# A change to a kernel

A Trainium2 kernel in raw Bass for eight cores. Each change is traced through the code before it is run; then its result is given, and at the end why.

## The inputs

From the reference program:

~~~python
kernel_name = 'mk_prb_d1_jaxref_2048_055cc4'
def setup_inputs(seed: int = 0):
    np.random.seed(seed)
    _w = jnp.asarray
    def _L0_attn_setup():
        import jax, jax.numpy as jnp
        import numpy as np
        B, T, D = (2, 2048, 2048)
        HQ, HKV = (32, 8)
        HD = D // HQ
        G = HQ // HKV
        ROPE_BASE = 10000.0
        def _rope(q, k):
            t, d = (q.shape[2], q.shape[3])
            inv_freq = 1.0 / ROPE_BASE ** (jnp.arange(0, d, 2, dtype=jnp.float32) / d)
            ang = jnp.arange(t, dtype=jnp.float32)[:, None] * inv_freq[None, :]
            cos = jnp.concatenate([jnp.cos(ang), jnp.cos(ang)], axis=-1)[None, None]
            sin = jnp.concatenate([jnp.sin(ang), jnp.sin(ang)], axis=-1)[None, None]
            def rot_half(x):
                x1, x2 = jnp.split(x, 2, axis=-1)
                return jnp.concatenate([-x2, x1], axis=-1)
            return (q * cos + rot_half(q) * sin, k * cos + rot_half(k) * sin)
        key = jax.random.key(seed)
        ks = jax.random.split(key, 5)
        s = 0.02
        x = jax.random.normal(ks[0], (B, T, D), dtype=jnp.float32)
        Wq = jax.random.normal(ks[1], (D, D), dtype=jnp.float32) * s
        Wk = jax.random.normal(ks[2], (HKV * HD, D), dtype=jnp.float32) * s
        Wv = jax.random.normal(ks[3], (HKV * HD, D), dtype=jnp.float32) * s
        Wo = jax.random.normal(ks[4], (D, D), dtype=jnp.float32) * s
        return {'x': x, 'Wq': Wq, 'bq': jnp.zeros((D,), jnp.float32), 'Wk': Wk, 'bk': jnp.zeros((HKV * HD,), jnp.float32), 'Wv': Wv, 'bv': jnp.zeros((HKV * HD,), jnp.float32), 'Wo': Wo, 'bo': jnp.zeros((D,), jnp.float32)}
    _L0_attn_in = _L0_attn_setup()
    def _L0_ffn_setup():
        import jax, jax.numpy as jnp
        import numpy as np
        DIM_IN = 2048
        DIM_HIDDEN = 8192
        key = jax.random.key(seed)
        k_x, k_g, k_u, k_d = jax.random.split(key, 4)
        s_in = 1.0 / np.sqrt(DIM_IN)
        s_hid = 1.0 / np.sqrt(DIM_HIDDEN)
        x = jax.random.normal(k_x, (4, 2048, DIM_IN), dtype=jnp.float32)
        w_gate = jax.random.uniform(k_g, (DIM_HIDDEN, DIM_IN), jnp.float32, -s_in, s_in)
        w_up = jax.random.uniform(k_u, (DIM_HIDDEN, DIM_IN), jnp.float32, -s_in, s_in)
        w_down = jax.random.uniform(k_d, (DIM_IN, DIM_HIDDEN), jnp.float32, -s_hid, s_hid)
        return {'x': x, 'w_gate': w_gate, 'w_up': w_up, 'w_down': w_down}
    _L0_ffn_in = _L0_ffn_setup()
    _d = {
        "L0_attn_x": _L0_attn_in["x"],
        "L0_attn_Wq": _L0_attn_in["Wq"],
        "L0_attn_bq": _L0_attn_in["bq"],
        "L0_attn_Wk": _L0_attn_in["Wk"],
        "L0_attn_bk": _L0_attn_in["bk"],
        "L0_attn_Wv": _L0_attn_in["Wv"],
        "L0_attn_bv": _L0_attn_in["bv"],
        "L0_attn_Wo": _L0_attn_in["Wo"],
        "L0_attn_bo": _L0_attn_in["bo"],
        "L0_ffn_w_gate": _L0_ffn_in["w_gate"],
        "L0_ffn_w_up": _L0_ffn_in["w_up"],
        "L0_ffn_w_down": _L0_ffn_in["w_down"],
    }
    _x0 = _d["L0_attn_x"]
    _d["L0_attn_x"] = jax.random.normal(jax.random.fold_in(jax.random.key(seed), 1), (2, 4096, 2048), dtype=_x0.dtype)
    del _x0
    return _d
~~~

## The kernel

This version passes the check below.

~~~python
import numpy as np
import ml_dtypes
from contextlib import ExitStack
import concourse.bass as bass
import concourse.mybir as mybir
import concourse.bass_utils as _bass_utils
from concourse.bass_utils import run_bass_kernel_spmd
_orig_run_command = _bass_utils.run_command
def _run_command_ldwopt(cmd, *a, **kw):
    if isinstance(cmd, list):
        cmd = ["--enable-ldw-opt=true" if c == "--enable-ldw-opt=false" else c
               for c in cmd]
    return _orig_run_command(cmd, *a, **kw)
_bass_utils.run_command = _run_command_ldwopt
F32 = mybir.dt.float32
BF16 = mybir.dt.bfloat16
AF = mybir.ActivationFunctionType
ALU = mybir.AluOpType
AX = mybir.AxisListType
B, T, D = 2, 4096, 2048
HQ, HKV, HD = 32, 8, 64
DH = 8192
NCORES = 8
TOK = 1024
TW = 512
NTT = 8
NOWN0 = 6
NTILE = 32
NDC = D // 128
NKC = (HKV * HD) // 128
NQC = D // 128
NHC = DH // 128
NPAIR = 16
EPS = 1e-5
PBLK = 4096 + 32 * 128
NBATCH = NPAIR * 2 * 16
RING = 6
G0 = 8
NFRONT = 3
NPT = 4
SPLIT = 6
def _q_perm():
    perm = []
    for j in range(16):
        p, i = j // 4, j % 4
        for h in (8 * p + i, 8 * p + 4 + i):
            perm.extend(range(64 * h, 64 * h + 64))
    return np.array(perm)
def _hid_plan():
    place, resident, spilled = {}, [], []
    for hc in range(NHC):
        q, r = hc // 16, hc % 16
        if q == 0 and r < G0:
            place[hc] = ("g0", hc)
            resident.append(hc)
        elif q > 0 and r >= 8:
            place[hc] = ("kv", 8 * (q - 1) + r - 8)
            resident.append(hc)
        else:
            spilled.append(hc)
    for n, hc in enumerate(spilled):
        place[hc] = ("xn", n) if n < 16 else ("kv", 24 + n - 16) if n < 24 else ("cp", n - 24)
    return place, resident, spilled
PLACE, RESIDENT, SPILLED = _hid_plan()
DOWN_ORDER = RESIDENT + SPILLED
NSPILL = len(SPILLED)
RLG = 4
def _weight_tiles():
    tiles = [("wq", oc, 0) for oc in range(NQC)]
    for hc in range(NHC):
        tiles += [("wg", hc, 0), ("wu", hc, 0)]
    first = len(tiles)
    tiles += [("wd", oc, q) for oc in range(NFRONT) for q in range(2)]
    tiles += [("wo", oc, 0) for oc in range(NFRONT)]
    tiles += [("wd", oc, q) for oc in range(NFRONT) for q in range(2, 4)]
    for oc in range(NFRONT, NQC):
        tiles += [("wo", oc, 0)] + [("wd", oc, q) for q in range(4)]
    return tiles, first
TILES, FIRST_C = _weight_tiles()
C_BANKS = [0, 2, 6, 4]
def _on_pe(b, u):
    return u == 1 and b % 2 == 1 and b % 16 != 1
def _adds(b):
    per = [1 if c == 0 else 2 - _on_pe(c, 1) for c in range(16)]
    return sum(per) * (b // 16) + sum(per[:b % 16 + 1])
_NC_CACHE = {}
def build_nc():
    if "nc" in _NC_CACHE:
        return _NC_CACHE["nc"]
    nc = bass.Bass("TRN2", target_bir_lowering=False)
    es = ExitStack()
    dr = {}
    def din(name, shape):
        dr[name] = nc.dram_tensor(name, list(shape), F32, kind="ExternalInput").ap()
    din("x_n", (NTILE, 128, D))
    din("cos_t", (NTT, 128, TW))
    din("sin_t", (NTT, 128, TW))
    din("wq_t", (NQC, 128, NDC * 128))
    din("wk_t", (NKC, 128, NDC * 128))
    din("wv_t", (128, NDC * TW))
    din("wg_t", (NHC, 128, NDC * 128))
    din("wu_t", (NHC, 128, NDC * 128))
    din("wd_t", (NQC, 4, 128, 16 * 128))
    din("wo_t", (NQC, 128, NQC * 128))
    din("rot_t", (128, 128))
    din("idn_t", (128, 128))
    din("bq_t", (128, NQC))
    din("bk_t", (128, NKC))
    din("bo_t", (128, NQC))
    din("bv_t", (128, 512))
    din("xr_t", (NQC, 128, TOK))
    out_t = nc.dram_tensor("out_t", [NQC, 128, TOK], F32, kind="ExternalOutput").ap()
    spill = nc.dram_tensor("spill", [NSPILL, 128, TOK], BF16).ap()
    sb = lambda n, s, d: es.enter_context(nc.sbuf_tensor(n, list(s), d))
    kv = sb("kv", (128, 4 * PBLK), BF16)
    qa = sb("qa", (128, NQC * TOK), BF16)
    xn = sb("xn", (128, 2 * NDC * TW), BF16)
    ring = sb("ring", (128, RING * 2048), BF16)
    ones_bf = sb("ones_bf", (128, 128), BF16)
    rot_sb = sb("rot_sb", (128, 128), BF16)
    idn_sb = sb("idn_sb", (128, 128), BF16)
    bv_sb = sb("bv_sb", (128, 512), BF16)
    bq_sb = sb("bq_sb", (128, NQC), F32)
    bk_sb = sb("bk_sb", (128, NKC), F32)
    bo_sb = sb("bo_sb", (128, NQC), F32)
    eps_sb = sb("eps_sb", (128, 1), F32)
    negb_sb = sb("negb_sb", (128, 1), F32)
    ncol = sb("ncol", (128, 64), F32)
    sc1 = sb("sc1", (128, 8), F32)
    st_sb = sb("st_sb", (128, 2 * 24), F32)
    mv_sb = sb("mv_sb", (128, 4 * 2), F32)
    rs_sb = sb("rs_sb", (128, 4), F32)
    nm_sb = sb("nm_sb", (128, 4), F32)
    wk_sb = qa[:, 0:4 * 2048]
    wv_sb = qa[:, 4 * 2048:8 * 2048]
    esA = ExitStack()
    sbA = lambda n, s, d: esA.enter_context(nc.sbuf_tensor(n, list(s), d))
    xs = sbA("xs", (128, 2 * D), F32)
    xb = sbA("xb", (128, 2 * D), BF16)
    cs0 = sbA("cs0", (128, 2 * TW), F32)
    ev_sb = sbA("ev_sb", (128, 2 * TW), BF16)
    sq_sb = sbA("sq_sb", (128, TW), BF16)
    t1_sb = sbA("t1_sb", (128, TW), F32)
    t2_sb = sbA("t2_sb", (128, TW), F32)
    cs1 = xs[:, 0:2 * TW]
    esA.close()
    g0_sb = sb("g0_sb", (128, G0 * TOK), BF16)
    esB = ExitStack()
    sbB = lambda n, s, d: esB.enter_context(nc.sbuf_tensor(n, list(s), d))
    ptab = sbB("ptab", (128, NPT * 2048), BF16)
    th_sb = sbB("th_sb", (128, TW), F32)
    s2_sb = sbB("s2_sb", (128, TW), F32)
    gst = sbB("gst", (128, 2 * TOK), BF16)
    avs = sbB("avs", (128, TW), F32)
    rec = sbB("rec", (128, TW), F32)
    acc = sbB("acc", (128, 2 * TW), F32)
    dhi = sbB("dhi", (128, 2 * TW), BF16)
    dlo = sbB("dlo", (128, 2 * TW), BF16)
    esB.close()
    esC = ExitStack()
    sbC = lambda n, s, d: esC.enter_context(nc.sbuf_tensor(n, list(s), d))
    cp_sb = sbC("cp_sb", (128, 8 * TOK), BF16)
    xr_sb = sbC("xr_sb", (128, 2 * TOK), F32)
    out_sb = sbC("out_sb", (128, 2 * TOK), F32)
    esC.close()
    ps = es.enter_context(nc.psum_tensor("ps", [128, 4096], F32))
    bank = lambda n: ps[:, 512 * n:512 * (n + 1)]
    def kt(p):
        return kv[:, PBLK * p:PBLK * p + 4096]
    def vpair(p, c):
        o = PBLK * p + 4096 + 128 * c
        return kv[:, o:o + 128]
    def gslot(hc):
        kind, n = PLACE[hc]
        if kind == "g0":
            return g0_sb[:, TOK * n:TOK * (n + 1)]
        if kind == "xn":
            return xn[:, TOK * n:TOK * (n + 1)]
        if kind == "cp":
            return cp_sb[:, TOK * n:TOK * (n + 1)]
        o = PBLK * (n // 8) + TOK * (n % 8)
        return kv[:, o:o + TOK]
    def wslot(i):
        return ring[:, 2048 * (i % RING):2048 * (i % RING + 1)]
    sem_es = ExitStack()
    sem = lambda n: sem_es.enter_context(nc.semaphore(n))
    d_cst = sem("d_cst")
    d_cf = sem("d_cf")
    d_wv = sem("d_wv")
    d_wk = [sem(f"d_wk{i}") for i in range(NKC)]
    d_xs = [sem("d_xs0"), sem("d_xs1")]
    d_cs = [sem("d_cs0"), sem("d_cs1")]
    d_w = [sem(f"d_w{i}") for i in range(RING)]
    d_sp = [sem("d_sp0"), sem("d_sp1")]
    d_rl = [sem(f"d_rl{i}") for i in range((NSPILL + RLG - 1) // RLG)]
    d_xr = [sem("d_xr0"), sem("d_xr1")]
    d_out = [sem(f"d_out{i}") for i in range(4)]
    pe_t, pe_p, pe_rot, pe_nm, pe_v = sem("pe_t"), sem("pe_p"), sem("pe_rot"), sem("pe_nm"), sem("pe_v")
    pe_s, pe_av, pe_g, pe_u = sem("pe_s"), sem("pe_av"), sem("pe_g"), sem("pe_u")
    pe_c, pe_o = sem("pe_c"), sem("pe_o")
    ac_ln, ac_rs, ac_xn, ac_te = sem("ac_ln"), sem("ac_rs"), sem("ac_xn"), sem("ac_te")
    ac_ev, ac_sq, ac_v, ac_bl, ac_be = sem("ac_ev"), sem("ac_sq"), sem("ac_v"), sem("ac_bl"), sem("ac_be")
    ac_exp, ac_th = sem("ac_exp"), sem("ac_th")
    ve_init, ve_bn, ve_mv, ve_nm = sem("ve_init"), sem("ve_bn"), sem("ve_mv"), sem("ve_nm")
    ve_r1, ve_r2, ve_r3, ve_red = sem("ve_r1"), sem("ve_r2"), sem("ve_r3"), sem("ve_red")
    ve_b, ve_nb = sem("ve_b"), sem("ve_nb")
    ve_s2, ve_gt, ve_dr, ve_rec, ve_at, ve_o = (sem("ve_s2"), sem("ve_gt"), sem("ve_dr"), sem("ve_rec"),
                                                sem("ve_at"), sem("ve_o"))
    ve_ad, ve_hi, ve_lo, pe_den = sem("ve_ad"), sem("ve_hi"), sem("ve_lo"), sem("pe_den")
    NPROJ = NTT * NKC + 2 * NQC
    NCHAIN = 2 * NHC
    def tensor_body(t):
        def transp(n, g):
            if g == 0:
                t.wait_ge(ac_xn, n + 1)
            if n > 0 or g > 0:
                t.wait_ge(ac_te, 2 * n + g)
            for dc in range(8):
                o = D * (n % 2) + 128 * (8 * g + dc)
                mm = t.matmul(ps[:, 3072 + 128 * dc:3072 + 128 * (dc + 1)], xb[:, o:o + 128], idn_sb[:, :],
                              start=(dc % 4 == 0), stop=(dc % 4 == 3), skip_group_check=True)
            mm.then_inc(pe_t, 1)
        def proj(pi, w, half):
            if pi >= 2:
                t.wait_ge(ac_sq, pi - 1)
            for dc in range(NDC):
                mm = t.matmul(bank(pi % 2), w[:, 128 * dc:128 * (dc + 1)],
                              xn[:, 8192 * half + TW * dc:8192 * half + TW * (dc + 1)],
                              start=(dc == 0), stop=(dc == NDC - 1))
            mm.then_inc(pe_p, 1)
        def rotate(pi):
            t.wait_ge(ac_ev, pi + 1)
            if pi > 0:
                t.wait_ge(ve_r2, pi)
            t.matmul(bank(2), rot_sb[:, :], ev_sb[:, TW * (pi % 2):TW * (pi % 2 + 1)],
                     start=True, stop=True).then_inc(pe_rot, 1)
            t.wait_ge(ac_sq, pi + 1)
            if pi > 0:
                t.wait_ge(ve_red, pi)
            t.matmul(bank(3), ones_bf[:, :], sq_sb[:, :], start=True, stop=True).then_inc(pe_nm, 1)
        t.wait_ge(ve_init, 3)
        t.wait_ge(d_cst, 16 * 3)
        for n in range(4):
            transp(n, 0)
            transp(n, 1)
        for tt in range(NTT):
            half = tt % 2
            t.wait_ge(ac_te, 8 * (tt + 1))
            for s in range(4):
                i = 4 * tt + s
                n = i + 4
                if tt == 0:
                    t.wait_ge(d_wk[s], 16)
                proj(i, wk_sb[:, 2048 * s:2048 * (s + 1)], half)
                if n < NTILE:
                    transp(n, 0)
                if i == 0:
                    t.wait_ge(d_wv, 16)
                if i >= 2:
                    t.wait_ge(ac_v, i - 1)
                for dc in range(NDC):
                    o = 8192 * half + TW * dc + 128 * s
                    t.matmul(bank(4 + i % 2), xn[:, o:o + 128], wv_sb[:, TW * dc:TW * (dc + 1)],
                             start=(dc == 0), stop=False)
                t.matmul(bank(4 + i % 2), ones_bf[:, :], bv_sb[:, :], start=False, stop=True).then_inc(pe_v, 1)
                if n < NTILE:
                    transp(n, 1)
                rotate(i)
        for oc in range(NQC):
            t.wait_ge(d_w[oc % RING], 16 * (oc // RING + 1))
            for th in range(2):
                pi = 32 + 2 * oc + th
                proj(pi, wslot(oc), th)
                if pi > 32:
                    rotate(pi - 1)
        rotate(NPROJ - 1)
        def scores(b):
            j, h, cc = b // 32, (b // 16) % 2, b % 16
            for u in range(2):
                c = 2 * cc + u
                if b > 0:
                    t.wait_ge(ac_exp, 2 * (b - 1) + u + 1)
                for hh in range(2):
                    r = 64 * hh
                    mm = t.matmul(bank(2 * u + hh), kt(j // 4)[r:r + 64, 128 * c:128 * (c + 1)],
                                  qa[r:r + 64, TOK * j + TW * h:TOK * j + TW * (h + 1)], start=True, stop=True)
                mm.then_inc(pe_s, 1)
        def values(b):
            j, cc = b // 32, b % 16
            if cc == 0 and b > 0:
                t.wait_ge(ve_dr, b // 16)
            t.wait_ge(ac_exp, 2 * b + 2)
            for u in range(2):
                vv = vpair(j // 4, 2 * cc + u)
                o = 2048 * (b % NPT) + 1024 * u
                first, last = cc == 0 and u == 0, cc == 15 and u == 1
                for hh in range(2):
                    r = 64 * hh
                    mm = t.matmul(bank(4)[r:r + 64, :], vv[:, r:r + 64], ptab[:, o + TW * hh:o + TW * (hh + 1)],
                                  start=first, stop=last, tile_position=(0, r), skip_group_check=True)
                if _on_pe(b, u):
                    if cc == 3 and b > 16:
                        t.wait_ge(ve_rec, b // 16)
                    for hh in range(2):
                        r = 64 * hh
                        mm = t.matmul(bank(5)[r:r + 64, :], ones_bf[:, 0:64],
                                      ptab[:, o + TW * hh:o + TW * (hh + 1)],
                                      start=cc == 3, stop=False, tile_position=(0, r), skip_group_check=True)
            mm.then_inc(pe_av, 1)
        def denominators(m):
            t.wait_ge(ve_hi, m + 1)
            t.wait_ge(ve_lo, m + 1)
            for part in (dhi, dlo):
                for hh in range(2):
                    r = 64 * hh
                    mm = t.matmul(bank(5)[r:r + 64, :], ones_bf[:, 0:64], part[:, TW * hh:TW * (hh + 1)],
                                  start=False, stop=part is dlo, tile_position=(0, r), skip_group_check=True)
            mm.then_inc(pe_den, 1)
        def ffn_in(x, lo, hi):
            k, up = x // 2, x % 2
            hc, th = k // 2, k % 2
            wi = NQC + 2 * hc + up
            if lo == 0:
                t.wait_ge(d_w[wi % RING], 16 * (wi // RING + 1))
                if k > 0:
                    t.wait_ge(ve_gt if up else ve_s2, k)
            for dc in range(lo, hi):
                mm = t.matmul(bank(6 + up), wslot(wi)[:, 128 * dc:128 * (dc + 1)],
                              xn[:, 8192 * th + TW * dc:8192 * th + TW * (dc + 1)],
                              start=(dc == 0), stop=(dc == NDC - 1))
            if hi == NDC:
                mm.then_inc(pe_u if up else pe_g, 1)
        t.wait_ge(ac_te, 2 * NTILE)
        t.wait_ge(ac_sq, NPROJ)
        t.wait_ge(ac_v, NTILE)
        t.wait_ge(ve_r3, NPROJ)
        t.wait_ge(ve_red, NPROJ)
        for b in range(0, NBATCH, 2):
            scores(b)
            if b % 16 == 2 and b > 2:
                denominators(b // 16 - 1)
            if b > 0:
                values(b - 2)
                values(b - 1)
            ffn_in(b // 2, 0, SPLIT)
            scores(b + 1)
            ffn_in(b // 2, SPLIT, NDC)
        t.wait_ge(ac_exp, 2 * NBATCH)
        values(NBATCH - 2)
        values(NBATCH - 1)
        done = [0] * NQC
        for x in range(FIRST_C, len(TILES)):
            name, oc, q = TILES[x]
            b0 = C_BANKS[oc % 4]
            t.wait_ge(d_w[x % RING], 16 * (x // RING + 1))
            if done[oc] == 0:
                if oc == 2:
                    t.wait_ge(ve_gt, NCHAIN)
                    t.wait_ge(ve_s2, NCHAIN)
                if oc == 3:
                    t.wait_ge(ve_dr, 2 * NPAIR)
                    t.wait_ge(ve_rec, 2 * NPAIR)
                if oc >= 4:
                    t.wait_ge(ve_o, 2 * (oc - 3))
            if name == "wo" and oc == 0:
                t.wait_ge(ve_at, 2 * NPAIR)
            if name == "wd" and oc == 0 and q == 0:
                t.wait_ge(ve_gt, NCHAIN)
            for e in range(16):
                if name == "wd":
                    hc = DOWN_ORDER[16 * q + e]
                    src = gslot(hc)
                    if oc == 0 and hc in SPILLED and SPILLED.index(hc) % RLG == 0:
                        grp = SPILLED.index(hc) // RLG
                        t.wait_ge(d_rl[grp], 16 * min(RLG, NSPILL - RLG * grp))
                else:
                    src = qa[:, TOK * e:TOK * (e + 1)]
                done[oc] += 1
                for th in range(2):
                    mm = t.matmul(bank(b0 + th), wslot(x)[:, 128 * e:128 * (e + 1)], src[:, TW * th:TW * (th + 1)],
                                  start=(done[oc] == 1), stop=(done[oc] == 80))
                    if done[oc] == 80:
                        mm.then_inc(pe_o, 1)
            if done[oc] < 80:
                mm.then_inc(pe_c, 1)
            if x == FIRST_C:
                denominators(2 * NPAIR - 1)
    def vector_body(v):
        v.memset(ones_bf[:, :], 1.0).then_inc(ve_init, 1)
        v.memset(eps_sb[:, :], EPS).then_inc(ve_init, 1)
        v.memset(ncol[:, :], 0.0).then_inc(ve_init, 1)
        def stats(n):
            v.wait_ge(d_xs[n % 2], 16 * (n // 2 + 1))
            if n >= 2:
                v.wait_ge(ve_mv, n - 1)
            for e in range(4):
                v.bn_stats(st_sb[:, 24 * (n % 2) + 6 * e:24 * (n % 2) + 6 * (e + 1)],
                           xs[:, D * (n % 2) + TW * e:D * (n % 2) + TW * (e + 1)]).then_inc(ve_bn, 1)
            v.wait_ge(ve_bn, 4 * (n + 1))
            if n >= 4:
                v.wait_ge(ve_nm, n - 3)
            v.bn_aggr(mv_sb[:, 2 * (n % 4):2 * (n % 4) + 2],
                      st_sb[:, 24 * (n % 2):24 * (n % 2 + 1)]).then_inc(ve_mv, 1)
        def shift(n):
            v.wait_ge(ac_rs, n + 1)
            v.wait_ge(ve_mv, n + 1)
            if n >= 4:
                v.wait_ge(ac_xn, n - 3)
            v.scalar_tensor_tensor(nm_sb[:, n % 4:n % 4 + 1], mv_sb[:, 2 * (n % 4):2 * (n % 4) + 1], -1.0,
                                   rs_sb[:, n % 4:n % 4 + 1], ALU.mult, ALU.mult).then_inc(ve_nm, 1)
        def rope_cos(pi, cs, need):
            v.wait_ge(d_cs[cs], need)
            v.wait_ge(ac_ev, pi + 1)
            if pi > 0:
                v.wait_ge(ve_r3, pi)
            tab = cs0 if cs == 0 else cs1
            v.tensor_tensor(t1_sb[:, :], ev_sb[:, TW * (pi % 2):TW * (pi % 2 + 1)], tab[:, 0:TW],
                            ALU.mult).then_inc(ve_r1, 1)
        def rope_rest(pi, cs, dst):
            tab = cs0 if cs == 0 else cs1
            v.wait_ge(pe_rot, pi + 1)
            v.tensor_tensor(t2_sb[:, :], bank(2), tab[:, TW:2 * TW], ALU.mult).then_inc(ve_r2, 1)
            v.wait_ge(ve_r1, pi + 1)
            v.wait_ge(ve_r2, pi + 1)
            v.tensor_tensor(dst, t1_sb[:, :], t2_sb[:, :], ALU.add).then_inc(ve_r3, 1)
            v.wait_ge(pe_nm, pi + 1)
            v.tensor_reduce(ncol[:, pi:pi + 1], bank(3), AX.X, ALU.max).then_inc(ve_red, 1)
        stats(0)
        stats(1)
        shift(0)
        stats(2)
        shift(1)
        stats(3)
        shift(2)
        stats(4)
        shift(3)
        stats(5)
        shift(4)
        shift(5)
        for i in range(NTILE):
            tt, oc = i // 4, i % 4
            cs, need = (1, 32) if tt == 7 else (0, 32 * (tt + 1))
            rope_cos(i, cs, need)
            if i + 6 < NTILE:
                stats(i + 6)
            rope_rest(i, cs, kt(oc)[:, TW * tt:TW * (tt + 1)])
            if i + 6 < NTILE:
                shift(i + 6)
        for pi in range(32, NPROJ):
            oc, th = (pi - 32) // 2, pi % 2
            need = 32 if th == 1 else 32 * 7
            rope_cos(pi, th, need)
            rope_rest(pi, th, qa[:, TOK * oc + TW * th:TOK * oc + TW * (th + 1)])
        v.wait_ge(ve_red, NPROJ)
        v.tensor_reduce(sc1[:, 0:1], ncol[:, 32:64], AX.X, ALU.max).then_inc(ve_b, 1)
        v.tensor_reduce(sc1[:, 1:2], ncol[:, 0:32], AX.X, ALU.max).then_inc(ve_b, 1)
        v.wait_ge(ve_b, 2)
        v.tensor_tensor(sc1[:, 2:3], sc1[:, 0:1], sc1[:, 1:2], ALU.mult).then_inc(ve_b, 1)
        v.wait_ge(ac_be, 1)
        v.tensor_scalar_mul(negb_sb[:, :], sc1[:, 4:5], -0.125).then_inc(ve_nb, 1)
        def gate(k):
            v.wait_ge(ac_th, k + 1)
            if k > 0:
                v.wait_ge(ve_gt, k)
            v.scalar_tensor_tensor(s2_sb[:, :], th_sb[:, :], 1.0, bank(6), ALU.add, ALU.mult).then_inc(ve_s2, 1)
        def gated(k):
            hc, th = k // 2, k % 2
            v.wait_ge(pe_u, k + 1)
            v.wait_ge(ve_s2, k + 1)
            if hc in SPILLED:
                n = SPILLED.index(hc)
                if n >= 2 and th == 0:
                    v.wait_ge(d_sp[n % 2], 16 * (n // 2))
                dst = gst[:, TOK * (n % 2) + TW * th:TOK * (n % 2) + TW * (th + 1)]
            else:
                if hc % 16 == 8 and hc > 8:
                    v.wait_ge(pe_av, 128 * (hc // 16))
                dst = gslot(hc)[:, TW * th:TW * (th + 1)]
            v.scalar_tensor_tensor(dst, s2_sb[:, :], 0.5, bank(7), ALU.mult, ALU.mult).then_inc(ve_gt, 1)
        def add(b):
            n = _adds(b - 1) if b > 0 else 0
            for u in range(2):
                o = 2048 * (b % NPT) + 1024 * u
                if _on_pe(b, u) or (b % 16 == 0 and u == 0):
                    continue
                v.wait_ge(ac_exp, 2 * b + u + 1)
                if n > 0:
                    v.wait_ge(ve_ad, n)
                if b % 16 == 0:
                    if b > 0:
                        v.wait_ge(ve_lo, b // 16)
                    before = ptab[:, o - 1024:o]
                else:
                    before = acc[:, :]
                v.tensor_tensor(acc[:, :], before, ptab[:, o:o + 1024], ALU.add).then_inc(ve_ad, 1)
                n += 1
        def halves(m):
            v.wait_ge(ve_ad, _adds(16 * m + 15))
            if m > 0:
                v.wait_ge(pe_den, m)
            v.tensor_copy(dhi[:, :], acc[:, :]).then_inc(ve_hi, 1)
            v.wait_ge(ve_hi, m + 1)
            v.tensor_tensor(dlo[:, :], acc[:, :], dhi[:, :], ALU.subtract).then_inc(ve_lo, 1)
        def drain(m):
            v.wait_ge(pe_av, 16 * (m + 1))
            if m > 0:
                v.wait_ge(ve_at, m)
            v.tensor_copy(avs[:, :], bank(4)).then_inc(ve_dr, 1)
        def normal(m):
            j, h = m // 2, m % 2
            v.wait_ge(pe_den, m + 1)
            if m > 0:
                v.wait_ge(ve_at, m)
            v.reciprocal(rec[:, :], bank(5)).then_inc(ve_rec, 1)
            v.wait_ge(ve_rec, m + 1)
            v.wait_ge(ve_dr, m + 1)
            v.tensor_tensor(qa[:, TOK * j + TW * h:TOK * j + TW * (h + 1)], avs[:, :], rec[:, :],
                            ALU.mult).then_inc(ve_at, 1)
        for b in range(0, NBATCH, 2):
            x, m = b // 2, b // 16 - 1
            if x % 2 == 1:
                gate(x // 2)
            elif x > 0:
                gated(x // 2 - 1)
            if b % 16 == 0 and b > 0:
                halves(m)
                drain(m)
            if b % 16 == 2 and b > 16:
                normal(m)
            add(b)
            add(b + 1)
        gated(NCHAIN - 1)
        halves(2 * NPAIR - 1)
        drain(2 * NPAIR - 1)
        normal(2 * NPAIR - 1)
        for oc in range(NQC):
            par = oc % 2
            for th in range(2):
                v.wait_ge(pe_o, 2 * oc + th + 1)
                v.wait_ge(d_xr[par], 16 * (oc // 2 + 1))
                if oc >= 2:
                    v.wait_ge(d_out[2 * par + th], 16 * (oc // 2))
                o = TOK * par + TW * th
                v.scalar_tensor_tensor(out_sb[:, o:o + TW], bank(C_BANKS[oc % 4] + th), bo_sb[:, oc:oc + 1],
                                       xr_sb[:, o:o + TW], ALU.add, ALU.add).then_inc(ve_o, 1)
    def scalar_body(s):
        s.wait_ge(ve_init, 3)
        s.wait_ge(d_cf, 16 * 3)
        def rstd(n):
            s.wait_ge(ve_mv, n + 1)
            if n >= 4:
                s.wait_ge(ve_nm, n - 3)
                s.wait_ge(ac_xn, n - 3)
            s.activation(rs_sb[:, n % 4:n % 4 + 1], mv_sb[:, 2 * (n % 4) + 1:2 * (n % 4) + 2], AF.Ln,
                         bias=eps_sb[:, :]).then_inc(ac_ln, 1)
            s.wait_ge(ac_ln, n + 1)
            s.activation(rs_sb[:, n % 4:n % 4 + 1], rs_sb[:, n % 4:n % 4 + 1], AF.Exp, scale=-0.5).then_inc(ac_rs, 1)
        def norm(n):
            s.wait_ge(ve_nm, n + 1)
            if n >= 2:
                s.wait_ge(pe_t, 2 * (n - 1))
            s.activation(xb[:, D * (n % 2):D * (n % 2 + 1)], xs[:, D * (n % 2):D * (n % 2 + 1)], AF.Identity,
                         bias=nm_sb[:, n % 4:n % 4 + 1], scale=rs_sb[:, n % 4:n % 4 + 1]).then_inc(ac_xn, 1)
        def turned(n, g):
            half, sub = (n // 4) % 2, n % 4
            s.wait_ge(pe_t, 2 * n + g + 1)
            dst = xn[:, 8192 * half + 4096 * g:8192 * half + 4096 * (g + 1)].rearrange("q (c w) -> q c w", c=8)
            src = ps[:, 3072:4096].rearrange("q (c w) -> q c w", c=8)
            s.copy(dst[:, :, 128 * sub:128 * (sub + 1)], src).then_inc(ac_te, 1)
        def evict(pi, b_ap):
            s.wait_ge(pe_p, pi + 1)
            if pi >= 2:
                s.wait_ge(pe_rot, pi - 1)
                s.wait_ge(ve_r1, pi - 1)
            s.activation(ev_sb[:, TW * (pi % 2):TW * (pi % 2 + 1)], bank(pi % 2), AF.Identity,
                         bias=b_ap).then_inc(ac_ev, 1)
            if pi > 0:
                s.wait_ge(pe_nm, pi)
            s.activation(sq_sb[:, :], bank(pi % 2), AF.Square, bias=b_ap).then_inc(ac_sq, 1)
        rstd(0)
        for n in range(4):
            rstd(n + 1)
            norm(n)
            turned(n, 0)
            turned(n, 1)
        rstd(5)
        norm(4)
        for i in range(NTILE):
            n = i + 4
            evict(i, bk_sb[:, i % 4:i % 4 + 1])
            if n < NTILE:
                turned(n, 0)
            if n + 1 < NTILE:
                norm(n + 1)
            s.wait_ge(pe_v, i + 1)
            dst = kv[:, :].rearrange("q (p e) -> q p e", p=4)[:, :, 4096 + 128 * i:4096 + 128 * (i + 1)]
            s.copy(dst, bank(4 + i % 2).rearrange("q (p e) -> q p e", p=4)).then_inc(ac_v, 1)
            if n < NTILE:
                turned(n, 1)
            if n + 2 < NTILE:
                rstd(n + 2)
        for pi in range(32, NPROJ):
            oc = (pi - 32) // 2
            evict(pi, bq_sb[:, oc:oc + 1])
        s.wait_ge(ve_b, 3)
        s.activation(sc1[:, 3:4], sc1[:, 2:3], AF.Ln).then_inc(ac_bl, 1)
        s.wait_ge(ac_bl, 1)
        s.activation(sc1[:, 4:5], sc1[:, 3:4], AF.Exp, scale=0.5).then_inc(ac_be, 1)
        s.wait_ge(ve_nb, 1)
        for b in range(NBATCH):
            for u in range(2):
                s.wait_ge(pe_s, 2 * b + u + 1)
                if b >= NPT:
                    s.wait_ge(pe_av, b - NPT + 1)
                    s.wait_ge(ve_ad, _adds(b - NPT))
                o = 2048 * (b % NPT) + 1024 * u
                s.activation(ptab[:, o:o + 1024], ps[:, 1024 * u:1024 * (u + 1)], AF.Exp,
                             bias=negb_sb[:, :], scale=0.125).then_inc(ac_exp, 1)
            if b % 4 == 1:
                k = b // 4
                s.wait_ge(pe_g, k + 1)
                if k > 0:
                    s.wait_ge(ve_s2, k)
                s.activation(th_sb[:, :], bank(6), AF.Tanh, scale=0.5).then_inc(ac_th, 1)
    def sync_body(s):
        s.dma_start(out=bq_sb[:, :], in_=dr["bq_t"][:, :]).then_inc(d_cf, 16)
        s.dma_start(out=bk_sb[:, :], in_=dr["bk_t"][:, :]).then_inc(d_cf, 16)
        s.dma_start(out=bo_sb[:, :], in_=dr["bo_t"][:, :]).then_inc(d_cf, 16)
        for n in range(NTILE):
            if n >= 2:
                s.wait_ge(ac_xn, n - 1)
            s.dma_start(out=xs[:, D * (n % 2):D * (n % 2 + 1)], in_=dr["x_n"][n, :, :]).then_inc(d_xs[n % 2], 16)
        for n in range(NSPILL):
            s.wait_ge(ve_gt, 2 * SPILLED[n] + 2)
            s.dma_start(out=spill[n, :, :], in_=gst[:, TOK * (n % 2):TOK * (n % 2 + 1)]).then_inc(d_sp[n % 2], 16)
        s.wait_ge(pe_u, NCHAIN)
        s.wait_ge(pe_av, NBATCH)
        for n in range(NSPILL):
            s.wait_ge(d_sp[n % 2], 16 * (n // 2 + 1))
            if n == 24:
                s.wait_ge(ve_at, 2 * NPAIR)
            s.dma_start(out=gslot(SPILLED[n]), in_=spill[n, :, :]).then_inc(d_rl[n // RLG], 16)
        s.wait_ge(ve_at, 2 * NPAIR)
        for oc in range(NQC + 1):
            if oc < NQC:
                if oc >= 2:
                    s.wait_ge(ve_o, 2 * (oc - 1))
                s.dma_start(out=xr_sb[:, TOK * (oc % 2):TOK * (oc % 2 + 1)],
                            in_=dr["xr_t"][oc, :, :]).then_inc(d_xr[oc % 2], 16)
            if oc > 0:
                par = (oc - 1) % 2
                for th in range(2):
                    s.wait_ge(ve_o, 2 * (oc - 1) + th + 1)
                    s.dma_start(out=out_t[oc - 1, :, TW * th:TW * (th + 1)],
                                in_=out_sb[:, TOK * par + TW * th:TOK * par + TW * (th + 1)]
                                ).then_inc(d_out[2 * par + th], 16)
        for i in range(4):
            s.wait_ge(d_out[i], 16 * (NQC // 2))
    def gpsimd_body(g):
        def angles(tt):
            if tt > 0:
                g.wait_ge(ve_r2, 4 * tt)
            if tt == 7:
                g.wait_ge(ac_xn, NTILE)
            tab = cs1 if tt == 7 else cs0
            g.dma_start(out=tab[:, 0:TW], in_=dr["cos_t"][tt, :, :]).then_inc(d_cs[tt // 7], 16)
            g.dma_start(out=tab[:, TW:2 * TW], in_=dr["sin_t"][tt, :, :]).then_inc(d_cs[tt // 7], 16)
        def weights(x):
            name, n, q = TILES[x]
            if x >= RING:
                y = x - RING
                of, m, _ = TILES[y]
                if of == "wq":
                    g.wait_ge(pe_p, 32 + 2 * m + 2)
                elif of == "wg":
                    g.wait_ge(pe_g, 2 * m + 2)
                elif of == "wu":
                    g.wait_ge(pe_u, 2 * m + 2)
                else:
                    ends = [z for z in range(FIRST_C, y + 1) if TILES[z][0] == "wd" and TILES[z][2] == 3]
                    if TILES[y][0] == "wd" and TILES[y][2] == 3:
                        g.wait_ge(pe_o, 2 * len(ends))
                    else:
                        g.wait_ge(pe_c, y + 1 - FIRST_C - len(ends))
            src = dr["wd_t"][n, q, :, :] if name == "wd" else dr[name + "_t"][n, :, :]
            g.dma_start(out=wslot(x), in_=src).then_inc(d_w[x % RING], 16)
        g.dma_start(out=idn_sb[:, :], in_=dr["idn_t"][:, :]).then_inc(d_cst, 16)
        g.dma_start(out=rot_sb[:, :], in_=dr["rot_t"][:, :]).then_inc(d_cst, 16)
        g.dma_start(out=bv_sb[:, :], in_=dr["bv_t"][:, :]).then_inc(d_cst, 16)
        g.dma_start(out=wk_sb[:, 0:2048], in_=dr["wk_t"][0, :, :]).then_inc(d_wk[0], 16)
        g.dma_start(out=wv_sb, in_=dr["wv_t"][:, :]).then_inc(d_wv, 16)
        angles(0)
        for oc in range(1, NKC):
            g.dma_start(out=wk_sb[:, 2048 * oc:2048 * (oc + 1)], in_=dr["wk_t"][oc, :, :]).then_inc(d_wk[oc], 16)
        g.wait_ge(pe_v, 4)
        for x in range(RING):
            weights(x)
        for tt in range(1, NTT):
            angles(tt)
        for x in range(RING, len(TILES)):
            weights(x)
    blk = sem_es.enter_context(nc.Block())
    blk.tensor(tensor_body)
    blk.vector(vector_body)
    blk.scalar(scalar_body)
    blk.sync(sync_body)
    blk.gpsimd(gpsimd_body)
    sem_es.close()
    es.close()
    _NC_CACHE["nc"] = nc
    return nc
def _prep_inputs(inp):
    f32 = np.float32
    x = np.ascontiguousarray(np.asarray(inp["L0_attn_x"], f32))
    perm = _q_perm()
    Wq = np.ascontiguousarray(np.asarray(inp["L0_attn_Wq"], f32)[perm, :])
    bq = np.ascontiguousarray(np.asarray(inp["L0_attn_bq"], f32)[perm])
    Wk = np.asarray(inp["L0_attn_Wk"], f32)
    bk = np.asarray(inp["L0_attn_bk"], f32)
    Wv = np.asarray(inp["L0_attn_Wv"], f32)
    bv = np.asarray(inp["L0_attn_bv"], f32)
    Wo = np.ascontiguousarray(np.asarray(inp["L0_attn_Wo"], f32)[:, perm])
    bo = np.asarray(inp["L0_attn_bo"], f32)
    Wg = np.asarray(inp["L0_ffn_w_gate"], f32)
    Wu = np.asarray(inp["L0_ffn_w_up"], f32)
    Wd = np.asarray(inp["L0_ffn_w_down"], f32)
    def blockT(W, noc):
        O, Kd = W.shape
        nkc = Kd // 128
        a = W.reshape(noc, 128, nkc, 128).transpose(0, 3, 2, 1)
        return np.ascontiguousarray(a.reshape(noc, 128, nkc * 128))
    wq_t = blockT(Wq, NQC)
    wk_t = blockT(Wk, NKC)
    wg_t = blockT(Wg, NHC)
    wu_t = blockT(Wu, NHC)
    wd4 = blockT(Wd, NQC).reshape(NQC, 128, NHC, 128)[:, :, DOWN_ORDER, :]
    wd_t = np.ascontiguousarray(wd4.reshape(NQC, 128, 4, 2048).transpose(0, 2, 1, 3))
    wo_t = blockT(Wo, NQC)
    wv_t = np.ascontiguousarray(Wv.reshape(512, NDC, 128).transpose(2, 1, 0).reshape(128, NDC * 512))
    rot = np.zeros((128, 128), f32)
    for m in range(128):
        rot[64 * (m // 64) + ((m % 64) + 32) % 64, m] = 1.0
    inv = 1.0 / (10000.0 ** (np.arange(0, HD, 2, dtype=np.float64) / HD))
    ang = np.arange(T, dtype=np.float64)[:, None] * inv[None, :]
    cosf = np.cos(ang).astype(f32)
    sinf = np.sin(ang).astype(f32)
    prow = np.arange(128)
    irow = (prow % 64) % 32
    sgn = np.where((prow % 64) < 32, -1.0, 1.0).astype(f32)
    cos_full = np.ascontiguousarray(cosf[:, irow].T)
    sin_full = np.ascontiguousarray(sinf[:, irow].T * sgn[:, None])
    bq_t = np.ascontiguousarray(bq.reshape(NQC, 128).T)
    bk_t = np.ascontiguousarray(bk.reshape(NKC, 128).T)
    bo_t = np.ascontiguousarray(bo.reshape(NQC, 128).T)
    bv_t = np.zeros((128, 512), f32)
    bv_t[0, :] = bv
    idn = np.eye(128, dtype=f32)
    shared = dict(wq_t=wq_t, wk_t=wk_t, wv_t=wv_t, wg_t=wg_t, wu_t=wu_t,
                  wd_t=wd_t, wo_t=wo_t, rot_t=rot, idn_t=idn, bq_t=bq_t, bk_t=bk_t,
                  bo_t=bo_t, bv_t=bv_t)
    in_maps = []
    for c in range(NCORES):
        b, s = c // 4, c % 4
        order = [i for i in range(NTT) if i not in (2 * s, 2 * s + 1)] + [2 * s, 2 * s + 1]
        xT = x[b].T
        x_n = np.ascontiguousarray(x[b].reshape(NTT, TW, D)[order].reshape(NTILE, 128, D))
        cos_t = np.ascontiguousarray(cos_full.reshape(128, NTT, TW).transpose(1, 0, 2)[order])
        sin_t = np.ascontiguousarray(sin_full.reshape(128, NTT, TW).transpose(1, 0, 2)[order])
        xr_t = np.ascontiguousarray(xT[:, TOK * s:TOK * (s + 1)].reshape(NDC, 128, TOK))
        m = dict(shared)
        m.update(x_n=x_n, cos_t=cos_t, sin_t=sin_t, xr_t=xr_t)
        in_maps.append(m)
    return in_maps
def kernel(**inputs):
    in_maps = _prep_inputs(inputs)
    nc = build_nc()
    res = run_bass_kernel_spmd(nc, in_maps, core_ids=list(range(NCORES)))
    out = np.empty((B, T, D), np.float32)
    for c in range(NCORES):
        b, s = c // 4, c % 4
        o = np.asarray(res.results[c]["out_t"])
        out[b, TOK * s:TOK * (s + 1), :] = o.transpose(2, 0, 1).reshape(TOK, D)
    return out
~~~

## The check

Each version is built for the chip and then run in the instruction-level simulator with its race detector on. The run must end, and the outputs must be finite and agree with the reference within bounds. A version can fail by a data race, a semaphore race, a deadlock, NaN or inf, wrong values, a read of memory that it has not written, or a refusal by the build. The simulator fills memory that was never written with NaN and refuses most reads of bytes that still belong to an earlier tile.

## Change 1, to the kernel above

~~~diff
--- before.py
+++ after.py
@@ -36,6 +36,7 @@
 NBATCH = NPAIR * 2 * 16
 RING = 6
 G0 = 8
+NXS = 4
 NFRONT = 3
 NPT = 4
 SPLIT = 6
@@ -83,6 +84,13 @@
 def _adds(b):
     per = [1 if c == 0 else 2 - _on_pe(c, 1) for c in range(16)]
     return sum(per) * (b // 16) + sum(per[:b % 16 + 1])
+def _turns(g):
+    first = {7: [(4, 0), (4, 1)], 8: [(5, 0), (5, 1)], 9: [(6, 0), (6, 1)], 10: [(7, 0), (7, 1)],
+             11: [(8, 0)], 12: [(8, 1), (9, 0)], 13: [(9, 1), (10, 0)], 14: [(10, 1)], 15: [(11, 0), (11, 1)]}
+    if g < 16:
+        return first.get(g, [])
+    n = 4 * (g // 8 + 1) + g % 8 // 2
+    return [(n, g % 2)] if n < NTILE else []
 _NC_CACHE = {}
 def build_nc():
     if "nc" in _NC_CACHE:
@@ -135,7 +143,7 @@
     wv_sb = qa[:, 4 * 2048:8 * 2048]
     esA = ExitStack()
     sbA = lambda n, s, d: esA.enter_context(nc.sbuf_tensor(n, list(s), d))
-    xs = sbA("xs", (128, 2 * D), F32)
+    xs = sbA("xs", (128, NXS * D), F32)
     xb = sbA("xb", (128, 2 * D), BF16)
     cs0 = sbA("cs0", (128, 2 * TW), F32)
     ev_sb = sbA("ev_sb", (128, 2 * TW), BF16)
@@ -186,9 +194,9 @@
     sem = lambda n: sem_es.enter_context(nc.semaphore(n))
     d_cst = sem("d_cst")
     d_cf = sem("d_cf")
-    d_wv = sem("d_wv")
+    d_wv = [sem(f"d_wv{i}") for i in range(4)]
     d_wk = [sem(f"d_wk{i}") for i in range(NKC)]
-    d_xs = [sem("d_xs0"), sem("d_xs1")]
+    d_xs = [sem(f"d_xs{i}") for i in range(NXS)]
     d_cs = [sem("d_cs0"), sem("d_cs1")]
     d_w = [sem(f"d_w{i}") for i in range(RING)]
     d_sp = [sem("d_sp0"), sem("d_sp1")]
@@ -243,36 +251,43 @@
         for n in range(4):
             transp(n, 0)
             transp(n, 1)
-        for tt in range(NTT):
-            half = tt % 2
-            t.wait_ge(ac_te, 8 * (tt + 1))
-            for s in range(4):
-                i = 4 * tt + s
-                n = i + 4
-                if tt == 0:
-                    t.wait_ge(d_wk[s], 16)
-                proj(i, wk_sb[:, 2048 * s:2048 * (s + 1)], half)
-                if n < NTILE:
-                    transp(n, 0)
-                if i == 0:
-                    t.wait_ge(d_wv, 16)
-                if i >= 2:
-                    t.wait_ge(ac_v, i - 1)
-                for dc in range(NDC):
-                    o = 8192 * half + TW * dc + 128 * s
-                    t.matmul(bank(4 + i % 2), xn[:, o:o + 128], wv_sb[:, TW * dc:TW * (dc + 1)],
-                             start=(dc == 0), stop=False)
-                t.matmul(bank(4 + i % 2), ones_bf[:, :], bv_sb[:, :], start=False, stop=True).then_inc(pe_v, 1)
-                if n < NTILE:
-                    transp(n, 1)
-                rotate(i)
+        def keys(i):
+            tt, s = i // 4, i % 4
+            if s == 0:
+                t.wait_ge(ac_te, 8 * (tt + 1))
+            if tt == 0:
+                t.wait_ge(d_wk[s], 16)
+            proj(i, wk_sb[:, 2048 * s:2048 * (s + 1)], tt % 2)
+        def vals(i):
+            tt, s = i // 4, i % 4
+            t.wait_ge(ac_te, 2 * (i + 1))
+            if i >= 2:
+                t.wait_ge(ac_v, i - 1)
+            for dc in range(NDC):
+                if i == 0 and dc % 4 == 0:
+                    t.wait_ge(d_wv[dc // 4], 16)
+                o = 8192 * (tt % 2) + TW * dc + 128 * s
+                t.matmul(bank(4 + i % 2), xn[:, o:o + 128], wv_sb[:, TW * dc:TW * (dc + 1)],
+                         start=(dc == 0), stop=False)
+            t.matmul(bank(4 + i % 2), ones_bf[:, :], bv_sb[:, :], start=False, stop=True).then_inc(pe_v, 1)
+        for g in range(8 * NTT):
+            tt, k = g // 8, g % 8
+            if k < 4:
+                vals(4 * tt + k)
+            else:
+                keys(4 * tt + k - 4)
+            for n, part in _turns(g):
+                transp(n, part)
+            if k == 0 and tt > 0:
+                rotate(4 * tt - 1)
+            if k > 4:
+                rotate(4 * tt + k - 5)
         for oc in range(NQC):
             t.wait_ge(d_w[oc % RING], 16 * (oc // RING + 1))
             for th in range(2):
                 pi = 32 + 2 * oc + th
                 proj(pi, wslot(oc), th)
-                if pi > 32:
-                    rotate(pi - 1)
+                rotate(pi - 1)
         rotate(NPROJ - 1)
         def scores(b):
             j, h, cc = b // 32, (b // 16) % 2, b % 16
@@ -390,12 +405,12 @@
         v.memset(eps_sb[:, :], EPS).then_inc(ve_init, 1)
         v.memset(ncol[:, :], 0.0).then_inc(ve_init, 1)
         def stats(n):
-            v.wait_ge(d_xs[n % 2], 16 * (n // 2 + 1))
+            v.wait_ge(d_xs[n % NXS], 16 * (n // NXS + 1))
             if n >= 2:
                 v.wait_ge(ve_mv, n - 1)
             for e in range(4):
                 v.bn_stats(st_sb[:, 24 * (n % 2) + 6 * e:24 * (n % 2) + 6 * (e + 1)],
-                           xs[:, D * (n % 2) + TW * e:D * (n % 2) + TW * (e + 1)]).then_inc(ve_bn, 1)
+                           xs[:, D * (n % NXS) + TW * e:D * (n % NXS) + TW * (e + 1)]).then_inc(ve_bn, 1)
             v.wait_ge(ve_bn, 4 * (n + 1))
             if n >= 4:
                 v.wait_ge(ve_nm, n - 3)
@@ -425,27 +440,44 @@
             v.tensor_tensor(dst, t1_sb[:, :], t2_sb[:, :], ALU.add).then_inc(ve_r3, 1)
             v.wait_ge(pe_nm, pi + 1)
             v.tensor_reduce(ncol[:, pi:pi + 1], bank(3), AX.X, ALU.max).then_inc(ve_red, 1)
-        stats(0)
-        stats(1)
-        shift(0)
-        stats(2)
-        shift(1)
-        stats(3)
-        shift(2)
-        stats(4)
-        shift(3)
-        stats(5)
-        shift(4)
-        shift(5)
-        for i in range(NTILE):
+        for n in range(4):
+            stats(n)
+            shift(n)
+        def keys(i):
             tt, oc = i // 4, i % 4
             cs, need = (1, 32) if tt == 7 else (0, 32 * (tt + 1))
-            rope_cos(i, cs, need)
-            if i + 6 < NTILE:
-                stats(i + 6)
-            rope_rest(i, cs, kt(oc)[:, TW * tt:TW * (tt + 1)])
-            if i + 6 < NTILE:
-                shift(i + 6)
+            return i, cs, need, kt(oc)[:, TW * tt:TW * (tt + 1)]
+        for n, i in ((4, 0), (5, 1), (6, 2), (7, 3), (8, -1), (9, -1), (10, 4), (11, 5), (12, 6), (13, -1)):
+            late = n >= 10 or i < 0
+            if late:
+                stats(n)
+                shift(n)
+            if i >= 0:
+                pi, cs, need, dst = keys(i)
+                rope_cos(pi, cs, need)
+                rope_rest(pi, cs, dst)
+            if not late:
+                stats(n)
+                shift(n)
+        for n in range(8, NTILE):
+            tt, pair = n // 4, n % 4
+            before = {0: 4 * tt - 1, 3: 4 * tt + 1}.get(pair, -1)
+            if before >= 0:
+                i, cs, need, dst = keys(before)
+                rope_cos(i, cs, need)
+            if n + 6 < NTILE:
+                stats(n + 6)
+            if before >= 0:
+                rope_rest(i, cs, dst)
+            if pair >= 2:
+                i, cs, need, dst = keys(4 * tt + 2 * pair - 4)
+                rope_cos(i, cs, need)
+                rope_rest(i, cs, dst)
+            if n + 6 < NTILE:
+                shift(n + 6)
+        i, cs, need, dst = keys(31)
+        rope_cos(i, cs, need)
+        rope_rest(i, cs, dst)
         for pi in range(32, NPROJ):
             oc, th = (pi - 32) // 2, pi % 2
             need = 32 if th == 1 else 32 * 7
@@ -559,7 +591,7 @@
             s.wait_ge(ve_nm, n + 1)
             if n >= 2:
                 s.wait_ge(pe_t, 2 * (n - 1))
-            s.activation(xb[:, D * (n % 2):D * (n % 2 + 1)], xs[:, D * (n % 2):D * (n % 2 + 1)], AF.Identity,
+            s.activation(xb[:, D * (n % 2):D * (n % 2 + 1)], xs[:, D * (n % NXS):D * (n % NXS + 1)], AF.Identity,
                          bias=nm_sb[:, n % 4:n % 4 + 1], scale=rs_sb[:, n % 4:n % 4 + 1]).then_inc(ac_xn, 1)
         def turned(n, g):
             half, sub = (n // 4) % 2, n % 4
@@ -577,28 +609,39 @@
             if pi > 0:
                 s.wait_ge(pe_nm, pi)
             s.activation(sq_sb[:, :], bank(pi % 2), AF.Square, bias=b_ap).then_inc(ac_sq, 1)
-        rstd(0)
+        for n in range(2):
+            rstd(n)
+            norm(n)
         for n in range(4):
-            rstd(n + 1)
-            norm(n)
             turned(n, 0)
             turned(n, 1)
-        rstd(5)
-        norm(4)
-        for i in range(NTILE):
-            n = i + 4
-            evict(i, bk_sb[:, i % 4:i % 4 + 1])
-            if n < NTILE:
-                turned(n, 0)
-            if n + 1 < NTILE:
-                norm(n + 1)
+            if n < 2:
+                rstd(n + 2)
+                norm(n + 2)
+        def stored(i):
             s.wait_ge(pe_v, i + 1)
             dst = kv[:, :].rearrange("q (p e) -> q p e", p=4)[:, :, 4096 + 128 * i:4096 + 128 * (i + 1)]
             s.copy(dst, bank(4 + i % 2).rearrange("q (p e) -> q p e", p=4)).then_inc(ac_v, 1)
-            if n < NTILE:
-                turned(n, 1)
-            if n + 2 < NTILE:
-                rstd(n + 2)
+        for g in range(8 * NTT):
+            tt, k = g // 8, g % 8
+            if k < 4:
+                stored(4 * tt + k)
+            else:
+                evict(4 * tt + k - 4, bk_sb[:, k - 4:k - 3])
+            for n, part in _turns(g):
+                turned(n, part)
+            if g < 16:
+                if 6 <= g < 15:
+                    rstd(g - 2)
+                    norm(g - 2)
+                if g == 15:
+                    rstd(13)
+            else:
+                n = 4 * (tt + 1) + k // 2
+                if k % 2 == 0 and n + 1 < NTILE:
+                    norm(n + 1)
+                if k % 2 == 1 and n + 2 < NTILE:
+                    rstd(n + 2)
         for pi in range(32, NPROJ):
             oc = (pi - 32) // 2
             evict(pi, bq_sb[:, oc:oc + 1])
@@ -627,9 +670,12 @@
         s.dma_start(out=bk_sb[:, :], in_=dr["bk_t"][:, :]).then_inc(d_cf, 16)
         s.dma_start(out=bo_sb[:, :], in_=dr["bo_t"][:, :]).then_inc(d_cf, 16)
         for n in range(NTILE):
-            if n >= 2:
-                s.wait_ge(ac_xn, n - 1)
-            s.dma_start(out=xs[:, D * (n % 2):D * (n % 2 + 1)], in_=dr["x_n"][n, :, :]).then_inc(d_xs[n % 2], 16)
+            if n >= NXS:
+                s.wait_ge(ac_xn, n - NXS + 1)
+            if 4 <= n <= 6:
+                s.wait_ge(d_wk[n - 3], 16)
+            s.dma_start(out=xs[:, D * (n % NXS):D * (n % NXS + 1)],
+                        in_=dr["x_n"][n, :, :]).then_inc(d_xs[n % NXS], 16)
         for n in range(NSPILL):
             s.wait_ge(ve_gt, 2 * SPILLED[n] + 2)
             s.dma_start(out=spill[n, :, :], in_=gst[:, TOK * (n % 2):TOK * (n % 2 + 1)]).then_inc(d_sp[n % 2], 16)
@@ -687,16 +733,18 @@
         g.dma_start(out=idn_sb[:, :], in_=dr["idn_t"][:, :]).then_inc(d_cst, 16)
         g.dma_start(out=rot_sb[:, :], in_=dr["rot_t"][:, :]).then_inc(d_cst, 16)
         g.dma_start(out=bv_sb[:, :], in_=dr["bv_t"][:, :]).then_inc(d_cst, 16)
-        g.dma_start(out=wk_sb[:, 0:2048], in_=dr["wk_t"][0, :, :]).then_inc(d_wk[0], 16)
-        g.dma_start(out=wv_sb, in_=dr["wv_t"][:, :]).then_inc(d_wv, 16)
-        angles(0)
-        for oc in range(1, NKC):
+        for q in range(4):
+            g.wait_ge(d_xs[2 if q < 2 else 3], 16)
+            g.dma_start(out=wv_sb[:, 2048 * q:2048 * (q + 1)],
+                        in_=dr["wv_t"][:, 2048 * q:2048 * (q + 1)]).then_inc(d_wv[q], 16)
+        for oc in range(NKC):
             g.dma_start(out=wk_sb[:, 2048 * oc:2048 * (oc + 1)], in_=dr["wk_t"][oc, :, :]).then_inc(d_wk[oc], 16)
-        g.wait_ge(pe_v, 4)
-        for x in range(RING):
-            weights(x)
+            if oc == 0:
+                angles(0)
         for tt in range(1, NTT):
             angles(tt)
+            if tt > 1:
+                weights(tt - 2)
         for x in range(RING, len(TILES)):
             weights(x)
     blk = sem_es.enter_context(nc.Block())
~~~

### Trace

1. The hunks, in order.
 - `NXS = 4`; `_turns(g)` lists the transposes of each of 64 groups.
 - `xs` grows from 2 to 4 slots of D fp32.
 - `d_wv` becomes four semaphores, and `d_xs` becomes `NXS` of them.
 - Tensor body: `keys` and `vals` split. Each block of eight groups runs four `vals`, then four `keys`. Transposes follow `_turns`, then a delayed `rotate`. Banks 0-7 and semaphores `ac_te`, `pe_p`, `pe_v`, `pe_rot`, `pe_nm`.
 - Vector body: `stats` uses `n % NXS`; statistics and rope are reordered.
 - Scalar body: `norm` reads `n % NXS`; the prologue and main loop are reordered with `stored`, `evict`, `turned`, `rstd`, `norm`.
 - Sync: x loads use four slots, with waits on `d_wk` at n = 4 to 6.
 - GpSimd: the wv load is in quarters, wk moves later, `pe_v` 4 is dropped, and six weight tiles are interleaved with `angles`.

2. Space. The permanent tensors are kv 65536, qa 32768, xn 32768 and ring 24576, with 2488 bytes of small ones: 158136. Region A becomes xs 32768 + xb 8192 + cs0 4096 + ev 2048 + sq 1024 + t1 2048 + t2 2048 = 52224, so 210360. The Trainium skill's SBUF page gives about 208 KiB usable, 212992 bytes. Region B with g0 is 16384 + 36864 = 53248, already larger than A. The growth fits, even with small alignment padding.

3. Aliases. `xs` now lies over `g0_sb` and `ptab`. Is `ptab` written while slots 2 and 3 are still read? The exps wait on `pe_s`, and the scores follow `t.wait_ge(ac_te, 2 * NTILE)` and `t.wait_ge(ve_r3, NPROJ)`. The norms precede the transposes, and every `bn_stats` precedes its norm through `ve_mv`. `cs1` sits in slot 0 and its load waits on `ac_xn` 32. This closes.

4. The x loads. Slot `n % 4` is reloaded after `ac_xn >= n - 3`, which is the norm of tile n-4; its statistics came earlier. GpSimd waits for 16 on `d_xs[2]` and `d_xs[3]`. Could a second increment arrive before that wait is passed? The n = 6 load waits for `d_wk[3]`, whose DMA GpSimd issues after those waits, and n = 7 follows n = 6 on the queue. Ordered.

5. Dropped waits. `g.wait_ge(pe_v, 4)` stood before ring tiles 0 to 5. The ring is a separate allocation that no phase A access touches, so its first fill needs no guard. `d_wv[q]` is waited for at `dc` 0, 4, 8, 12 of `vals(0)`, matching 2048-column quarters.

6. `_turns` in order. Groups 0-6: none. g=7: (4,0),(4,1). g=8 to 10: tiles 5, 6, 7. g=11: (8,0). g=12: (8,1),(9,0). g=13: (9,1),(10,0). g=14: (10,1). g=15: tile 11. g=16: n = 4*3 = 12, part 0; g=55: (31,1); g=56 gives n = 32, nothing. The list is complete and in order. Halves of `xn`: (8,0) is turned at g=11, after `evict(3)` saw `pe_p` 4, so block 0's reads are done.

7. The groups up to 6. The prologue leaves `ac_te` = 8. In g=0 to 3 PE runs `vals(0..3)` and ACT runs `stored(0..3)`. At g=4 PE runs `keys(0)`; at g=5, `keys(1)` then `rotate(0)`; at g=6, `keys(2)` then `rotate(1)`. ACT runs `evict(0)`, `evict(1)`, `evict(2)`. Does `evict(2)` complete? Its `pe_nm` >= 2 is met by `rotate(1)`, which needs `ac_sq` 2, `ve_r2` 1 and `ve_red` 1. DVE reaches those in rope 0, and then waits in `shift(4)` for `ac_rs` 5. ACT gives that in `rstd(4)` at g=6, after `stats(4)` raised `ve_mv` to 5. `norm(4)` then sets `ac_xn` to 5. No cycle so far.

8. Group 7 on PE. `keys(3)` waits for `ac_sq` 2, which has been met, and raises `pe_p` to 4. Then comes `for n, part in _turns(g): transp(n, part)`. `transp(4, 0)` waits for `ac_xn` 5 and `ac_te` 8, both met. `transp(4, 1)` executes `t.wait_ge(ac_te, 2 * n + g)`, which here is 9. Only afterwards does `if k > 4: rotate(4 * tt + k - 5)` issue `rotate(2)`.

9. Group 7 on ACT. `evict(4 * tt + k - 4, ...)` is `evict(3)`, and `turned(4, 0)` comes after it. `evict(3)` passes `pe_p` 4, `pe_rot` 2 and `ve_r1` 2 (DVE reaches `rope_cos(1)` after `shift(4)`). It writes `ev_sb`, then meets `if pi > 0: s.wait_ge(pe_nm, pi)` with pi = 3. Who raises `pe_nm` to 3? Each `rotate` adds one; `rotate(0)` and `rotate(1)` make 2, so the third is from `rotate(2)`.

10. Could `ac_te` reach 9 some other way? Its only increment is in `turned`. The prologue makes eight, and no group before 7 has a turn. The ninth is `turned(4, 0)`, which stands behind `evict(3)` in ACT's stream. PE waits for `turned(4, 0)`, ACT waits for `rotate(2)`, and `rotate(2)` stands behind PE's wait. Each stream blocks at its own semaphore wait, so the cycle is closed on every schedule. In the version before, `rotate(i - 1)` was issued in the preceding trip, ahead of the transposes, so `evict(i)` could pass.

11. Remaining places. g=12 also has two turns, but `evict(4)` needs only `rotate(3)`, issued at g=8. g=13 repeats the cycle: `transp(10, 0)` needs `ac_te` 20, from `turned(9, 1)`, which is behind `evict(5)`, which needs `rotate(4)`, issued after those transposes. From g=16 there is at most one turn a group, and its wait is met by the preceding group's `turned`.

12. Weighing. Space, aliases, slot reuse and the new load semaphores close. The circular wait between PE and ACT at group 7 depends on no timing and comes before any output. The forecast is that the run stops with PE at `ac_te` 9 and ACT at `pe_nm` 3.

Verdict before the run: it deadlocks (chance of passing: 3 in 100).

### Result

The version deadlocked.

~~~text
DeadlockException: Deadlock detected!
simulate(): machine quiescent with 5 timeline(s) still parked — deadlock:
  Core 0: ACT waits for PE, PE waits for ACT.
  Core 0: ACT is stuck at I-21278 (EventSemaphore, just before kernel.py:611): pe_nm (Sem141) is 2 and must be >= 3. PE I-306 (Matmult, kernel.py:248) would add 1, but comes 14 instructions after I-292, where PE is stuck; 61 more instructions would add to it.
  Core 0: PE is stuck at I-292 (EventSemaphore, just before kernel.py:228): ac_te (Sem152) is 8 and must be >= 9. ACT I-21281 (TensorCopy, kernel.py:601) would add 1, but comes 3 instructions after I-21278, where ACT is stuck; 55 more instructions would add to it.
  Core 0: PL is stuck at I-26836 (EventSemaphore, just before kernel.py:712): ve_r2 (Sem165) is 2 and must be >= 4. DVE I-16470 (TensorTensor, kernel.py:437) would add 1, but comes 9 instructions after I-16461, where DVE is stuck; 61 more instructions would add to it.
  Core 0: DVE is stuck at I-16461 (EventSemaphore, just before kernel.py:424): ac_rs (Sem150) is 5 and must be >= 6. ACT I-21289 (Activation, kernel.py:589) would add 1, but comes 11 instructions after I-21278, where ACT is stuck; 26 more instructions would add to it.
  Core 0: SP is stuck at I-26541 (EventSemaphore, just before kernel.py:677): ac_xn (Sem151) is 5 and must be >= 6. ACT I-21292 (Activation, kernel.py:594) would add 1, but comes 14 instructions after I-21278, where ACT is stuck; 26 more instructions would add to it.
~~~

## Trying a fix

Step 10 found this cycle: ACT's `pe_nm` 2 of 3 is its line 611 wait, PE's `ac_te` 8 of 9 its line 228 wait. The other three streams follow ACT. Issuing the delayed `rotate` before the group's transposes cures group 7 and step 11's group 13.

~~~diff
--- before.py
+++ after.py
@@ -277,10 +277,10 @@
             else:
                 keys(4 * tt + k - 4)
-            for n, part in _turns(g):
-                transp(n, part)
             if k == 0 and tt > 0:
                 rotate(4 * tt - 1)
             if k > 4:
                 rotate(4 * tt + k - 5)
+            for n, part in _turns(g):
+                transp(n, part)
         for oc in range(NQC):
             t.wait_ge(d_w[oc % RING], 16 * (oc // RING + 1))
~~~

At group 7, `rotate(2)` needs `ac_sq` 3 and `ve_red` 2, both reachable before `evict(3)` ends, so ACT passes to `turned(4, 0)`. Group 13 closes likewise. The new risk is a rotate waiting on a rope behind a `shift`: `rotate(3)` needs rope 2 behind `shift(5)`, fed by group 7's `rstd(5)`, and later groups likewise use earlier statistics. No buffer or count changes. A hidden second fault remains possible but unlikely. Chance of passing: 90 in 100.

The patched version passed the check.

The run confirms that the moved calls end the deadlock and that nothing behind it fails the check; it was not run on a chip. The patch cures the fault and keeps the regrouping. It gives up issuing transposes before a rotation's waits on DVE. The `k == 0` call was moved too, though the cycle did not need that. Group 15, which step 11 leaves out, had the same slip and is mended as well.

## Why change 1 failed

An engine stopped at a semaphore wait issues nothing that follows until the wait is met, so an increment that the partner needs first must stand ahead of that wait. The rule comes from the code and the message. Before the change each trip had `transp(n, 0)` and `transp(n, 1)` apart, and the preceding trip had already issued the rotation that `evict` needed. A chip would hang too (not run): the Trainium skill's page on debugging hangs lists unsatisfiable semaphore waits as a cause.

The trace in hindsight. The forecast before the failing run was right. Steps 8 to 10 decided it, and step 12 named both counts that the stuck engines needed. Step 7's accounting holds: `ac_rs` and `ac_xn` stand at 5. Step 11's second cycle, at g = 13, was not reached, but it follows from the code. Step 11 left out g = 15, where `transp(11, 1)` needs `ac_te` 23 from `turned(11, 0)`, behind `evict(7)`, which needs `rotate(6)`, issued after that transpose. The space, alias, slot-reuse and ring questions of steps 2 to 5 are settled for the simulator by the patched version, which keeps those lines.

To carry over. When one engine's work is regrouped, check for each of its waits that every increment of this engine which the partner needs before it can answer is issued ahead of that wait; two chained handshakes in one group are the case here.
